# Source layout of long statements in the sync, GpSimd, scalar, tensor and vector programs of a fused LSTM and demodulated-linear kernel

A Trainium2 kernel in raw Bass, reviewed for correctness before it was run.

## The reference

~~~python
import numpy as np
import jax
import jax.numpy as jnp
def _softmax(x, axis=-1):
    return jax.nn.softmax(x, axis=axis)
def _gelu(x):
    return jax.nn.gelu(x, approximate=True)
def _silu(x):
    return jax.nn.silu(x)
def _sigmoid(x):
    return jax.nn.sigmoid(x)
def _layernorm(x, axis=-1, eps=1e-05):
    m = jnp.mean(x, axis=axis, keepdims=True)
    v = jnp.var(x, axis=axis, keepdims=True)
    return (x - m) / jnp.sqrt(v + eps)
def _scatter_add(tgt, idx, src, axis=0):
    return tgt.at[idx].add(src)
def _segment_sum(src, seg, n):
    return jax.ops.segment_sum(src, seg, n)
kernel_name = 'mk_cond_resid_d2_seqx_r4_0dcb30'
def setup_inputs(seed: int=0):
    np.random.seed(seed)
    _w = jnp.asarray
    def _rec_inputs():
        import jax
        import jax.numpy as jnp
        _rk = jax.random.key(seed)
        x = -0.000125 + 0.9999 * jax.random.normal(jax.random.fold_in(_rk, 1), (2, 1024, 256), jnp.float32)
        _lenS = 1024 - jax.random.randint(jax.random.fold_in(_rk, 7), (2,), 0, max(1, 1024 // 4) + 1, jnp.int32)
        _lenS2 = 1024 - jax.random.randint(jax.random.fold_in(_rk, 8), (2,), 0, max(1, 1024 // 4) + 1, jnp.int32)
        cond_1024 = -0.00493535 + 1.00056 * jax.random.normal(jax.random.fold_in(_rk, 11), (2, 256), jnp.float32)
        return (x, cond_1024)
    x, cond_1024 = _rec_inputs()
    def _L0_cond_setup():
        import jax, jax.numpy as jnp
        import numpy as np
        N, T, D, H = (64, 128, 256, 256)
        def lstm_scan(x, h0, Wx, Wh, b):
            xW = jnp.einsum('ntd,dg->ntg', x, Wx) + b
            Hdim = h0.shape[1]
            c0 = jnp.zeros_like(h0)
            def step(carry, xw_t):
                prev_h, prev_c = carry
                a = xw_t + prev_h @ Wh
                i = jax.nn.sigmoid(a[:, :Hdim])
                f = jax.nn.sigmoid(a[:, Hdim:2 * Hdim])
                o = jax.nn.sigmoid(a[:, 2 * Hdim:3 * Hdim])
                g = jnp.tanh(a[:, 3 * Hdim:])
                next_c = f * prev_c + i * g
                next_h = o * jnp.tanh(next_c)
                return ((next_h, next_c), next_h)
            _, hs = jax.lax.scan(step, (h0, c0), jnp.swapaxes(xW, 0, 1))
            return jnp.swapaxes(hs, 0, 1)
        key = jax.random.key(seed)
        k1, k2, k3, k4 = jax.random.split(key, 4)
        x = jax.random.normal(k1, (N, T, D), dtype=jnp.float32)
        h0 = jax.random.normal(k2, (N, H), dtype=jnp.float32)
        Wx = jax.random.normal(k3, (D, 4 * H), dtype=jnp.float32) / np.sqrt(D)
        Wh = jax.random.normal(k4, (H, 4 * H), dtype=jnp.float32) / np.sqrt(H)
        b = jnp.zeros((4 * H,), dtype=jnp.float32)
        return {'x': x, 'h0': h0, 'Wx': Wx, 'Wh': Wh, 'b': b}
    _L0_cond_all = _L0_cond_setup()
    _L0_cond_in = {k: v for k, v in _L0_cond_all.items() if k in ('Wx', 'Wh', 'b')}
    del _L0_cond_all
    def _L1_cond_setup():
        import jax, jax.numpy as jnp
        import numpy as np
        IN_FEATURES = 256
        OUT_FEATURES = 256
        BATCH = 32
        SEQ = 256
        EPS = 1e-08
        key = jax.random.key(seed)
        k1, k2, k3 = jax.random.split(key, 3)
        Efou = jax.random.normal(k1, (BATCH, SEQ, IN_FEATURES), dtype=jnp.float32)
        y = jax.random.normal(k2, (BATCH, IN_FEATURES), dtype=jnp.float32)
        weight = jax.random.normal(k3, (IN_FEATURES, OUT_FEATURES), dtype=jnp.float32)
        return {'Efou': Efou, 'y': y, 'weight': weight}
    _L1_cond_all = _L1_cond_setup()
    _L1_cond_in = {k: v for k, v in _L1_cond_all.items() if k in ('weight',)}
    del _L1_cond_all
    return {'x': x, 'cond_1024': cond_1024, 'L0_cond_Wx': _L0_cond_in['Wx'], 'L0_cond_Wh': _L0_cond_in['Wh'], 'L0_cond_b': _L0_cond_in['b'], 'L1_cond_weight': _L1_cond_in['weight']}
def reference(x, cond_1024, L0_cond_Wx, L0_cond_Wh, L0_cond_b, L1_cond_weight):
    import jax
    import jax.numpy as jnp
    def _L0_cond_ref(x, h0, Wx, Wh, b):
        import jax, jax.numpy as jnp
        import numpy as np
        N, T, D, H = (64, 128, 256, 256)
        def lstm_scan(x, h0, Wx, Wh, b):
            xW = jnp.einsum('ntd,dg->ntg', x, Wx) + b
            Hdim = h0.shape[1]
            c0 = jnp.zeros_like(h0)
            def step(carry, xw_t):
                prev_h, prev_c = carry
                a = xw_t + prev_h @ Wh
                i = jax.nn.sigmoid(a[:, :Hdim])
                f = jax.nn.sigmoid(a[:, Hdim:2 * Hdim])
                o = jax.nn.sigmoid(a[:, 2 * Hdim:3 * Hdim])
                g = jnp.tanh(a[:, 3 * Hdim:])
                next_c = f * prev_c + i * g
                next_h = o * jnp.tanh(next_c)
                return ((next_h, next_c), next_h)
            _, hs = jax.lax.scan(step, (h0, c0), jnp.swapaxes(xW, 0, 1))
            return jnp.swapaxes(hs, 0, 1)
        return lstm_scan(x, h0, Wx, Wh, b)
    def _L1_cond_ref(Efou, y, weight):
        import jax, jax.numpy as jnp
        import numpy as np
        IN_FEATURES = 256
        OUT_FEATURES = 256
        BATCH = 32
        SEQ = 256
        EPS = 1e-08
        scale = 1.0 / np.sqrt(np.float32(weight.shape[0]))
        ys = y * scale
        d = jax.lax.rsqrt(jnp.einsum('bi,io->bo', ys * ys, weight * weight) + EPS)
        out = jnp.einsum('bsi,io->bso', Efou * ys[:, None, :], weight) * d[:, None, :]
        return out
    x = x + _L0_cond_ref(x, cond_1024, L0_cond_Wx, L0_cond_Wh, L0_cond_b)
    x = x + _L1_cond_ref(x, cond_1024, L1_cond_weight)
    return x
_drawn_inputs = setup_inputs
def setup_inputs(seed=0):
    import zlib
    import numpy as np
    out = dict(_drawn_inputs(seed))
    spreads = {'L0_cond_b': (0.0, 0.1)}
    factors = {}
    for name, (base, spread) in spreads.items():
        noise = np.random.default_rng([zlib.crc32(name.encode()), seed]).standard_normal(out[name].shape)
        drawn = base * np.exp(spread * noise) if base else spread * noise
        out[name] = jnp.asarray(drawn.astype(out[name].dtype))
    for name, factor in factors.items():
        out[name] = (out[name] * factor).astype(out[name].dtype)
    return out
~~~

## The kernel before

This version passed the check below.

~~~python
import concourse.bass as bass
from concourse import mybir
from contextlib import ExitStack
P = 128
EPS = 1e-8
F32 = mybir.dt.float32
ACT = mybir.ActivationFunctionType
ALU = mybir.AluOpType
def build(nc, x, cond, Wx, Wh, b, w, out):
    B, SEQ, D = x.shape
    K = D // P
    G = 4
    Q = P // G
    T = 8
    ROWS = T * B
    SETS = 2
    NB = 8
    BODY = NB * T
    R = BODY
    NBODY = SEQ // BODY
    I_, F_, O_, G_ = range(G)
    NU, NF = 3 * B, 2 * B
    NT = NU + NF + B
    SEL = ([(3 * bb + 1, G_, bb) for bb in range(B)] + [(3 * bb + 2, I_, bb) for bb in range(B)]
           + [(NU + 2 * bb + 1, F_, bb) for bb in range(B)] + [(NU + NF + bb, O_, bb) for bb in range(B)])
    C0 = 3
    CELL_COLS = 16
    SCAN1_OUT = slice(C0, C0 + 2 * NU - 1, 2)
    SCAN2_IN = slice(C0 + 1, C0 + 1 + 3 * NF - 2, 3)
    CELL_IN = slice(C0 + 1, C0 + 1 + 6 * B - 5, 6)
    XSTEP = 1
    YSTEPS = list(range(2, 8))
    YDONE = YSTEPS[-1] + 1
    PRODUCTS = 2
    HEAD = 64
    PIECE = 64
    PIECES = P // PIECE
    HC = 2 * K
    ctx = ExitStack()
    with ctx:
        def sb(name, shape):
            return ctx.enter_context(nc.sbuf_tensor(name, shape, F32))
        def sem(name):
            return ctx.enter_context(nc.semaphore(name))
        wx_sb = sb("wx_sb", [P, K, G * D])
        wh_sb = sb("wh_sb", [P, K, G * D])
        bias_sb = sb("bias_sb", [P, G * D])
        ones = sb("ones", [P, Q])
        ident = sb("ident", [P, P])
        sel = sb("sel", [P, T, NT])
        xin = sb("xin", [P, D])
        xT = sb("xT", [P, K, SEQ + R, B])
        xblk = sb("xblk", [P, SETS, K, T, B])
        hst = sb("hst", [P, SETS, K, T * (Q + B)])
        xh = sb("xh", [P, K, B, R])
        gates = sb("gates", [P, K, P])
        scan1_add = sb("scan1_add", [P, NU])
        cell = sb("cell", [P, K, CELL_COLS])
        warmed = sb("warmed", [P, 1])
        tanhc = sb("tanhc", [P, K, B])
        condT = sb("condT", [P, K, B])
        ysq = sb("ysq", [P, K, B])
        yscale = sb("yscale", [P, K, B])
        w_sb = sb("w_sb", [P, K, D])
        wsq = sb("wsq", [P, K, D])
        demod = sb("demod", [P, B, D])
        wmod = sb("wmod", [P, B, K, D])
        ores = sb("ores", [P, NBODY + 1, D])
        pA = [[ctx.enter_context(nc.psum_tensor(f"pA{s}{j}", [P, 512], F32)) for j in range(K)] for s in range(SETS)]
        pT = [ctx.enter_context(nc.psum_tensor(f"pT{j}", [P, 512], F32)) for j in range(K)]
        pX = [ctx.enter_context(nc.psum_tensor(f"pX{s}", [P, 512], F32)) for s in range(2)]
        x_loaded, cond_loaded, w_loaded, wx_loaded, wh_loaded, bias_loaded, out_written = (sem(n) for n in (
            "x_loaded", "cond_loaded", "w_loaded", "wx_loaded", "wh_loaded", "bias_loaded", "out_written"))
        buffers_zeroed, ident_zeroed, ident_ready, operands_ready = (sem(n) for n in (
            "buffers_zeroed", "ident_zeroed", "ident_ready", "operands_ready"))
        ys_ready, squares_ready, demod_summed, demod_added, demod_rooted, demod_ready, wmod_ready = (sem(n) for n in (
            "ys_ready", "squares_ready", "demod_summed", "demod_added", "demod_rooted", "demod_ready", "wmod_ready"))
        x_transposed, xT_ready, xblk_ready, block_filled = (sem(n) for n in (
            "x_transposed", "xT_ready", "xblk_ready", "block_filled"))
        xh_ready, result_summed, result_ready = (sem(n) for n in ("xh_ready", "result_summed", "result_ready"))
        sums_ready = [sem(f"sums_ready{j}") for j in range(K)]
        sigmoids_ready = [sem(f"sigmoids_ready{j}") for j in range(K)]
        gates_transposed = [sem(f"gates_transposed{j}") for j in range(K)]
        u_ready = [sem(f"u_ready{j}") for j in range(K)]
        cell_ready = [sem(f"cell_ready{j}") for j in range(K)]
        cells_kept = sem("cells_kept")
        tanh_ready = [sem(f"tanh_ready{j}") for j in range(K)]
        h_ready = [sem(f"h_ready{j}") for j in range(K)]
        block = ctx.enter_context(nc.Block())
        def chunk(q, j):
            return slice(q * D + j * P, q * D + (j + 1) * P)
        def hcols(ls, j):
            blk, t = divmod(ls, T)
            return hst[:, blk % SETS, j, (Q + B) * t:(Q + B) * t + B]
        @block.sync
        def _(sp):
            def load(body):
                for bb in range(B):
                    sp.dma_start(xin[bb * R:(bb + 1) * R, :], x[bb, bass.ds(body * R, R), :]).then_inc(x_loaded, 16)
            def store(body):
                for bb in range(B):
                    sp.dma_start(out[bb, bass.ds(body * R, R), :],
                                 ores[bb * R:(bb + 1) * R, bass.ds(body + 1, 1), :].rearrange("p o d -> p (o d)")).then_inc(out_written, 16)
            load(0)
            sp.dma_start(w_sb[:, :, :], w.rearrange("(k p) o -> p k o", p=P)).then_inc(w_loaded, 16)
            sp.dma_start(wx_sb[:, :, :], Wx.rearrange("(k p) g -> p k g", p=P)).then_inc(wx_loaded, 16)
            for body in (1, 2):
                sp.wait_ge(x_transposed, K * body)
                load(body)
            with sp.Fori(1, NBODY - 2) as it:
                sp.wait_ge(x_transposed, it * K + 2 * K)
                load(it + 2)
                sp.wait_ge(result_ready, it + 1)
                store(it - 1)
            sp.wait_ge(x_transposed, NBODY * K)
            load(NBODY - 1)
            for body in range(NBODY - 3, NBODY):
                sp.wait_ge(result_ready, body + 2)
                store(body)
            sp.wait_ge(out_written, 16 * B * NBODY)
        @block.gpsimd
        def _(pool):
            pool.memset(ident[:, :], 0.0).then_inc(ident_zeroed, 1)
            pool.wait_ge(ident_zeroed, 1)
            pool.affine_select(out=ident[:, :], in_=ident[:, :], compare_op=ALU.not_equal, fill=1.0,
                               base=0, pattern=[[-1, P]], channel_multiplier=1).then_inc(ident_ready, 1)
            for n in range(HC):
                pool.memset(xh[:, n // 2, :, n % 2 * (R // 2):(n % 2 + 1) * (R // 2)], 0.0).then_inc(xh_ready, 1)
            pool.wait_ge(xT_ready, K)
            pool.tensor_copy(xblk[:, 0, :, :, :], xT[:, :, 0:T, :]).then_inc(xblk_ready, 1)
            with pool.Fori(0, NBODY) as it:
                for n in range(NB):
                    st = n % SETS
                    blk = it * NB + n
                    pool.wait_ge(block_filled, blk + 1)
                    pool.wait_ge(xh_ready, blk * HC + HC)
                    if n == NB - 1:
                        pool.wait_ge(xT_ready, it * K + 2 * K)
                    pool.tensor_copy(xblk[:, 1 - st, :, :, :], xT[:, :, bass.ds((it * NB + (n + 1)) * T, T), :]).then_inc(xblk_ready, 1)
                    for j in range(K):
                        pool.wait_ge(h_ready[j], (it * NB + (n + 1)) * T + 1)
                    if n == 0:
                        pool.wait_ge(result_summed, it + 1)
                    for j in range(K):
                        diag = [hst[:, m, j, :].rearrange("p (t c) -> p t c", c=Q + B)[:, :, 0:B] for m in range(SETS)]
                        xhj = xh[:, j, :, n * T:(n + 1) * T].rearrange("p b t -> p t b")
                        pool.tensor_tensor(xhj[:, 0:T - 1, :], xblk[:, st, j, 0:T - 1, :],
                                           diag[st][:, 1:T, :], ALU.add).then_inc(xh_ready, 1)
                        pool.tensor_tensor(xhj[:, T - 1:T, :], xblk[:, st, j, T - 1:T, :],
                                           diag[1 - st][:, 0:1, :], ALU.add).then_inc(xh_ready, 1)
        @block.scalar
        def _(act):
            for bb in range(B):
                act.dma_start(condT[:, :, bb], cond[bb, :].rearrange("(k p) -> p k", p=P),
                              allow_slow_non_contiguous=True).then_inc(cond_loaded, 16)
            act.wait_ge(buffers_zeroed, 1)
            act.dma_start(bias_sb[0:1, :], b.rearrange("(a n) -> a n", a=1)).then_inc(bias_loaded, 16)
            act.dma_start(wh_sb[:, :, :], Wh.rearrange("(k p) g -> p k g", p=P)).then_inc(wh_loaded, 16)
            act.wait_ge(demod_added, 1)
            act.activation(demod[:, :, :], demod[:, :, :], ACT.Sqrt).then_inc(demod_rooted, 1)
            act.activation(warmed[:, :], ones[:, 0:1], ACT.Sigmoid)
            def result(slot):
                act.wait_ge(result_summed, slot + 1)
                act.activation(ores[:, bass.ds(slot, 1), :].rearrange("p o d -> p (o d)"), pX[0][:, 0:D], ACT.Copy).then_inc(result_ready, 1)
            with act.Fori(0, NBODY) as it:
                i = it * BODY
                for ls in range(BODY):
                    st, t = divmod(ls, T)
                    st %= SETS
                    for j in range(K):
                        act.wait_ge(sums_ready[j], i + (ls + 1))
                        for lo in range(0, P, PIECE):
                            act.activation(gates[:, j, lo:lo + PIECE], pA[st][j][:, lo:lo + PIECE], ACT.Sigmoid).then_inc(sigmoids_ready[j], 1)
                    for j in range(K):
                        act.wait_ge(cell_ready[j], i + (ls + 1))
                        act.activation(tanhc[:, j, :], pT[j][:, NT + 1:NT + NF:2], ACT.Tanh, scale=2.0).then_inc(tanh_ready[j], 1)
                    if ls == YDONE:
                        result(it)
            result(NBODY)
        @block.tensor
        def _(pe):
            def transposes(k):
                pe.transpose(pX[1][:, k * P:(k + 1) * P], xin[:, k * P:(k + 1) * P], ident[:, :]).then_inc(x_transposed, 1)
            pe.wait_ge(ident_ready, 1)
            pe.wait_ge(x_loaded, 16 * B)
            for k in range(K):
                transposes(k)
            pe.wait_ge(squares_ready, 1)
            for bb in range(B):
                for k in range(K):
                    last = pe.matmul(pX[0][:, bb * D:(bb + 1) * D], ysq[:, k, bb:bb + 1].broadcast_to([P, P]), wsq[:, k, :],
                                     start=(k == 0), stop=(k == K - 1))
            last.then_inc(demod_summed, 1)
            def filler(bank):
                pe.matmul(pX[bank][0:Q, 3 * P:4 * P], ones[:, :], wh_sb[:, 0, 0:P], start=True, stop=True)
            def fill(st, j, part):
                for q in range(G):
                    if part == 0:
                        last = pe.matmul(pA[st][j][q * Q:(q + 1) * Q, 0:P], ones[:, :], bias_sb[:, chunk(q, j)], start=True, stop=False, skip_group_check=True)
                    else:
                        last = pe.matmul(pA[st][j][q * Q:q * Q + ROWS, 0:P], xblk[:, st, part - 1, :, :],
                                         wx_sb[:, part - 1, chunk(q, j)], start=False, stop=False, skip_group_check=True)
                return last
            FILLS = [(j, part) for j in range(K) for part in range(1 + K)]
            def rec(st, t, j, k, lo=0, hi=P):
                M = B * (t + 1)
                for q in range(G):
                    last = pe.matmul(pA[st][j][q * Q:q * Q + M, lo:hi], hst[:, st, k, Q * t:Q * t + M],
                                     wh_sb[:, k, q * D + j * P + lo:q * D + j * P + hi],
                                     start=False, stop=True, skip_group_check=True)
                return last
            pe.wait_ge(operands_ready, 4)
            pe.wait_ge(xblk_ready, 1)
            for j, part in FILLS:
                last = fill(0, j, part)
            last.then_inc(block_filled, 1)
            for _ in range(24):
                filler(1)
            LAYER = ([(k, wmod, lo) for k in range(K) for lo in range(0, D, P)] + [(k, ident, k * P) for k in range(K)])
            def layer(n):
                k, what, lo = LAYER[n]
                for bb in range(B):
                    rhs = ident[:, :] if what is ident else wmod[:, bb, k, lo:lo + P]
                    last = pe.matmul(pX[0][bb * R:(bb + 1) * R, lo:lo + P], xh[:, k, bb, :], rhs, start=(n == 0),
                                     stop=(n == len(LAYER) - 1), skip_group_check=True)
                if n == len(LAYER) - 1:
                    last.then_inc(result_summed, 1)
            with pe.Fori(0, NBODY) as it:
                i = it * BODY
                for ls in range(BODY):
                    blk, t = divmod(ls, T)
                    st = blk % SETS
                    pe.wait_ge(h_ready[0], i + (ls + 1))
                    rec(st, t, 0, 0)
                    rec(st, t, 1, 0, 0, HEAD)
                    pe.wait_ge(h_ready[1], i + (ls + 1))
                    rec(st, t, 0, 1).then_inc(sums_ready[0], 1)
                    rec(st, t, 1, 0, HEAD, P)
                    pe.wait_ge(cells_kept, i + (ls + 1))
                    rec(st, t, 1, 1).then_inc(sums_ready[1], 1)
                    for j in range(K):
                        for n in range(PIECES):
                            lo = n * PIECE
                            pe.wait_ge(sigmoids_ready[j], (i + ls) * PIECES + (n + 1))
                            last = pe.matmul(pT[j][lo:lo + PIECE, 0:NT], gates[:, j, lo:lo + PIECE], sel[:, t, :], start=True, stop=True)
                        last.then_inc(gates_transposed[j], 1)
                    work = 0
                    n = t - (T - len(FILLS))
                    if n >= 0:
                        work = 1
                        if n == 0:
                            pe.wait_ge(xblk_ready, it * NB + (blk + 2))
                        last = fill(1 - st, *FILLS[n])
                        if n == len(FILLS) - 1:
                            last.then_inc(block_filled, 1)
                    if ls == XSTEP:
                        pe.wait_ge(x_loaded, it * (16 * B) + 2 * 16 * B)
                        for k in range(K):
                            transposes(k)
                    if ls in YSTEPS:
                        work += 1
                        if ls == YSTEPS[0]:
                            pe.wait_ge(xh_ready, it * (NB * HC) + HC)
                        layer(YSTEPS.index(ls))
                    for _ in range(PRODUCTS - work):
                        filler(0 if ls < YSTEPS[0] else 1)
            pe.wait_ge(xh_ready, (NBODY * NB + 1) * HC)
            for n in range(len(LAYER)):
                layer(n)
        @block.vector
        def _(dve):
            dve.memset(bias_sb[:, :], 0.0).then_inc(buffers_zeroed, 1)
            dve.memset(ones[:, :], 1.0).then_inc(operands_ready, 1)
            dve.memset(hst[:, :, :, :], 0.0).then_inc(buffers_zeroed, 1)
            dve.memset(sel[:, :, :], 0.0).then_inc(buffers_zeroed, 1)
            dve.memset(cell[:, :, :], 0.0).then_inc(buffers_zeroed, 1)
            dve.memset(scan1_add[:, :], 0.0).then_inc(buffers_zeroed, 1)
            dve.wait_ge(buffers_zeroed, 5)
            dve.memset(scan1_add[:, 0:NU:3], 1.0)
            dve.memset(scan1_add[:, 1:NU:3], -0.5)
            dve.wait_ge(ident_ready, 1)
            for n, q, bb in SEL:
                dve.tensor_copy(sel[:, :, n], ident[:, q * Q + bb:q * Q + ROWS:B])
            def untangle(k, row):
                dve.wait_ge(x_transposed, row // R * K + K)
                dve.tensor_copy(xT[:, k, bass.ds(row, R), :].rearrange("p t b -> p b t"),
                                pX[1][:, k * P:(k + 1) * P].rearrange("p (b t) -> p b t", b=B)).then_inc(xT_ready, 1)
            for k in range(K):
                untangle(k, 0)
            dve.wait_ge(cond_loaded, 16 * B)
            dve.tensor_scalar(yscale[:, :, :], condT[:, :, :], 1.0 / D ** 0.5, None, ALU.mult).then_inc(ys_ready, 1)
            dve.wait_ge(ys_ready, 1)
            dve.tensor_tensor(ysq[:, :, :], yscale[:, :, :], yscale[:, :, :], ALU.mult)
            dve.wait_ge(w_loaded, 16)
            dve.tensor_tensor(wsq[:, :, :], w_sb[:, :, :], w_sb[:, :, :], ALU.mult).then_inc(squares_ready, 1)
            g_cols = slice(G_ * D, (G_ + 1) * D)
            dve.wait_ge(bias_loaded, 16)
            dve.tensor_scalar(bias_sb[:, g_cols], bias_sb[:, g_cols], 2.0, None, ALU.mult).then_inc(operands_ready, 1)
            dve.wait_ge(wx_loaded, 16)
            dve.tensor_scalar(wx_sb[:, :, g_cols], wx_sb[:, :, g_cols], 2.0, None, ALU.mult).then_inc(operands_ready, 1)
            dve.wait_ge(wh_loaded, 16)
            dve.tensor_scalar(wh_sb[:, :, g_cols], wh_sb[:, :, g_cols], 2.0, None, ALU.mult).then_inc(operands_ready, 1)
            dve.wait_ge(demod_summed, 1)
            dve.tensor_scalar(demod[:, :, :], pX[0][:, :].rearrange("p (b d) -> p b d", b=B), EPS, None,
                              ALU.add).then_inc(demod_added, 1)
            dve.wait_ge(demod_rooted, 1)
            dve.reciprocal(demod[:, :, :], demod[:, :, :]).then_inc(demod_ready, 1)
            dve.wait_ge(demod_ready, 1)
            for bb in range(B):
                for k in range(K):
                    dve.scalar_tensor_tensor(out=wmod[:, bb, k, :], in0=w_sb[:, k, :], scalar=yscale[:, k, bb:bb + 1],
                                             in1=demod[:, bb, :], op0=ALU.mult, op1=ALU.mult).then_inc(wmod_ready, 1)
            dve.wait_ge(wmod_ready, B * K)
            dve.memset(tanhc[:, :, :], 0.0).then_inc(cells_kept, 1)
            for j in range(K):
                dve.tensor_copy(hcols(0, j), condT[:, j, :]).then_inc(h_ready[j], 1)
            with dve.Fori(0, NBODY) as it:
                i = it * BODY
                for ls in range(BODY):
                    blk, t = divmod(ls, T)
                    if t == T - 1:
                        dve.wait_ge(xh_ready, it * (NB * HC) + (blk + 1) * HC)
                    for step, j in (("u", 0), ("cell", 0), ("u", 1), ("h", 0), ("cell", 1), ("keep", 0), ("h", 1), ("keep", 1)):
                        if step == "u":
                            dve.wait_ge(gates_transposed[j], i + (ls + 1))
                            dve.tensor_tensor_scan(cell[:, j, SCAN1_OUT], pT[j][:, 0:NU], scan1_add[:, :], 0.0,
                                                   ALU.mult, ALU.add).then_inc(u_ready[j], 1)
                        elif step == "cell":
                            dve.wait_ge(u_ready[j], i + (ls + 1))
                            dve.tensor_tensor_scan(pT[j][:, NT:NT + NF], pT[j][:, NU:NU + NF],
                                                   cell[:, j, SCAN2_IN], 0.0, ALU.mult, ALU.add).then_inc(cell_ready[j], 1)
                        elif step == "keep":
                            dve.wait_ge(cell_ready[j], i + (ls + 1))
                            keep = dve.tensor_copy(cell[:, j, CELL_IN], pT[j][:, NT + 1:NT + NF:2])
                            if j == K - 1:
                                keep.then_inc(cells_kept, 1)
                        else:
                            dve.wait_ge(tanh_ready[j], i + (ls + 1))
                            dve.tensor_tensor(hcols(ls + 1, j), tanhc[:, j, :], pT[j][:, NU + NF:NT], ALU.mult).then_inc(h_ready[j], 1)
                    if ls == XSTEP + 1:
                        for k in range(K):
                            untangle(k, (it + 1) * R)
_INS = ['x', 'cond_1024', 'L0_cond_Wx', 'L0_cond_Wh', 'L0_cond_b', 'L1_cond_weight']
_OUTS = [((2, 1024, 256), 'float32')]
def kernel(**inputs):
    import numpy as _np
    import concourse.bacc as _bacc
    from concourse import mybir as _mybir
    from concourse.bass_utils import run_bass_kernel_spmd as _run
    nc = _bacc.Bacc("TRN2", target_bir_lowering=False, num_devices=1)
    arrays, args = {}, []
    for name in _INS:
        a = _np.ascontiguousarray(inputs[name])
        arrays[f"in_{name}_dram"] = a
        args.append(nc.dram_tensor(f"in_{name}_dram", a.shape, _mybir.dt.from_np(a.dtype), kind="ExternalInput").ap())
    for i, (shape, dtype) in enumerate(_OUTS):
        dt = _mybir.dt.from_np(_np.dtype(dtype))
        args.append(nc.dram_tensor(f"out_{i}_dram", shape, dt, kind="ExternalOutput").ap())
    build(nc, *args)
    r = _run(nc, [arrays], core_ids=[0])
    got = tuple(r.results[0][f"out_{i}_dram"] for i in range(len(_OUTS)))
    return got[0]
~~~

## The change

The edit wraps statements that ran past the line limit, in all five engine programs of the recurrent kernel. Each operand, keyword argument and semaphore increment is meant to stay where it was. The instruction streams, the step order on the vector engine and the semaphore counts should be those of the earlier version, with source that is easier to read.

~~~diff
--- before.py
+++ after.py
@@ -99,9 +99,10 @@
                     sp.dma_start(xin[bb * R:(bb + 1) * R, :], x[bb, bass.ds(body * R, R), :]).then_inc(x_loaded, 16)
             def store(body):
                 for bb in range(B):
                     sp.dma_start(out[bb, bass.ds(body * R, R), :],
-                                 ores[bb * R:(bb + 1) * R, bass.ds(body + 1, 1), :].rearrange("p o d -> p (o d)")).then_inc(out_written, 16)
+                                 ores[bb * R:(bb + 1) * R, bass.ds(body + 1, 1), :].rearrange("p o d -> p (o d)")
+                                 ).then_inc(out_written, 16)
             load(0)
             sp.dma_start(w_sb[:, :, :], w.rearrange("(k p) o -> p k o", p=P)).then_inc(w_loaded, 16)
             sp.dma_start(wx_sb[:, :, :], Wx.rearrange("(k p) g -> p k g", p=P)).then_inc(wx_loaded, 16)
             for body in (1, 2):
@@ -135,9 +136,10 @@
                     pool.wait_ge(block_filled, blk + 1)
                     pool.wait_ge(xh_ready, blk * HC + HC)
                     if n == NB - 1:
                         pool.wait_ge(xT_ready, it * K + 2 * K)
-                    pool.tensor_copy(xblk[:, 1 - st, :, :, :], xT[:, :, bass.ds((it * NB + (n + 1)) * T, T), :]).then_inc(xblk_ready, 1)
+                    pool.tensor_copy(xblk[:, 1 - st, :, :, :],
+                                     xT[:, :, bass.ds((it * NB + (n + 1)) * T, T), :]).then_inc(xblk_ready, 1)
                     for j in range(K):
                         pool.wait_ge(h_ready[j], (it * NB + (n + 1)) * T + 1)
                     if n == 0:
                         pool.wait_ge(result_summed, it + 1)
@@ -160,21 +162,24 @@
             act.activation(demod[:, :, :], demod[:, :, :], ACT.Sqrt).then_inc(demod_rooted, 1)
             act.activation(warmed[:, :], ones[:, 0:1], ACT.Sigmoid)
             def result(slot):
                 act.wait_ge(result_summed, slot + 1)
-                act.activation(ores[:, bass.ds(slot, 1), :].rearrange("p o d -> p (o d)"), pX[0][:, 0:D], ACT.Copy).then_inc(result_ready, 1)
+                act.activation(ores[:, bass.ds(slot, 1), :].rearrange("p o d -> p (o d)"), pX[0][:, 0:D],
+                               ACT.Copy).then_inc(result_ready, 1)
             with act.Fori(0, NBODY) as it:
                 i = it * BODY
                 for ls in range(BODY):
                     st, t = divmod(ls, T)
                     st %= SETS
                     for j in range(K):
                         act.wait_ge(sums_ready[j], i + (ls + 1))
                         for lo in range(0, P, PIECE):
-                            act.activation(gates[:, j, lo:lo + PIECE], pA[st][j][:, lo:lo + PIECE], ACT.Sigmoid).then_inc(sigmoids_ready[j], 1)
+                            act.activation(gates[:, j, lo:lo + PIECE], pA[st][j][:, lo:lo + PIECE],
+                                           ACT.Sigmoid).then_inc(sigmoids_ready[j], 1)
                     for j in range(K):
                         act.wait_ge(cell_ready[j], i + (ls + 1))
-                        act.activation(tanhc[:, j, :], pT[j][:, NT + 1:NT + NF:2], ACT.Tanh, scale=2.0).then_inc(tanh_ready[j], 1)
+                        act.activation(tanhc[:, j, :], pT[j][:, NT + 1:NT + NF:2], ACT.Tanh,
+                                       scale=2.0).then_inc(tanh_ready[j], 1)
                     if ls == YDONE:
                         result(it)
             result(NBODY)
         @block.tensor
@@ -195,9 +200,10 @@
                 pe.matmul(pX[bank][0:Q, 3 * P:4 * P], ones[:, :], wh_sb[:, 0, 0:P], start=True, stop=True)
             def fill(st, j, part):
                 for q in range(G):
                     if part == 0:
-                        last = pe.matmul(pA[st][j][q * Q:(q + 1) * Q, 0:P], ones[:, :], bias_sb[:, chunk(q, j)], start=True, stop=False, skip_group_check=True)
+                        last = pe.matmul(pA[st][j][q * Q:(q + 1) * Q, 0:P], ones[:, :], bias_sb[:, chunk(q, j)],
+                                         start=True, stop=False, skip_group_check=True)
                     else:
                         last = pe.matmul(pA[st][j][q * Q:q * Q + ROWS, 0:P], xblk[:, st, part - 1, :, :],
                                          wx_sb[:, part - 1, chunk(q, j)], start=False, stop=False, skip_group_check=True)
                 return last
@@ -241,9 +247,10 @@
                     for j in range(K):
                         for n in range(PIECES):
                             lo = n * PIECE
                             pe.wait_ge(sigmoids_ready[j], (i + ls) * PIECES + (n + 1))
-                            last = pe.matmul(pT[j][lo:lo + PIECE, 0:NT], gates[:, j, lo:lo + PIECE], sel[:, t, :], start=True, stop=True)
+                            last = pe.matmul(pT[j][lo:lo + PIECE, 0:NT], gates[:, j, lo:lo + PIECE], sel[:, t, :],
+                                             start=True, stop=True)
                         last.then_inc(gates_transposed[j], 1)
                     work = 0
                     n = t - (T - len(FILLS))
                     if n >= 0:
@@ -319,9 +326,10 @@
                 for ls in range(BODY):
                     blk, t = divmod(ls, T)
                     if t == T - 1:
                         dve.wait_ge(xh_ready, it * (NB * HC) + (blk + 1) * HC)
-                    for step, j in (("u", 0), ("cell", 0), ("u", 1), ("h", 0), ("cell", 1), ("keep", 0), ("h", 1), ("keep", 1)):
+                    for step, j in (("u", 0), ("cell", 0), ("u", 1), ("h", 0), ("cell", 1), ("keep", 0), ("h", 1),
+                                    ("keep", 1)):
                         if step == "u":
                             dve.wait_ge(gates_transposed[j], i + (ls + 1))
                             dve.tensor_tensor_scan(cell[:, j, SCAN1_OUT], pT[j][:, 0:NU], scan1_add[:, :], 0.0,
                                                    ALU.mult, ALU.add).then_inc(u_ready[j], 1)
@@ -335,9 +343,10 @@
                             if j == K - 1:
                                 keep.then_inc(cells_kept, 1)
                         else:
                             dve.wait_ge(tanh_ready[j], i + (ls + 1))
-                            dve.tensor_tensor(hcols(ls + 1, j), tanhc[:, j, :], pT[j][:, NU + NF:NT], ALU.mult).then_inc(h_ready[j], 1)
+                            dve.tensor_tensor(hcols(ls + 1, j), tanhc[:, j, :], pT[j][:, NU + NF:NT],
+                                              ALU.mult).then_inc(h_ready[j], 1)
                     if ls == XSTEP + 1:
                         for k in range(K):
                             untangle(k, (it + 1) * R)
 _INS = ['x', 'cond_1024', 'L0_cond_Wx', 'L0_cond_Wh', 'L0_cond_b', 'L1_cond_weight']
~~~

## The check

The check is the build for the chip, then a run in the instruction-level simulator with its race detector on. The run must end, and the outputs must be finite and agree with the reference within bounds. The ways it can end:

A. it passes
B. a data race: two accesses to the same memory (SBUF, PSUM or DRAM) that nothing orders, a PSUM bank conflict among them
C. a semaphore race: a wait that different increments can meet, or an increment or clear that is not ordered with a wait and can change what the wait sees
D. deadlock or hang: instructions wait on each other for ever, whether the build finds the cycle, the simulator stops, or the run times out
E. NaN or inf turns up in an output or on the way
F. wrong values: finite, but they differ from the reference by more than the check allows
G. a read of memory that was never written or still holds another tile's data, or an access out of bounds
H. the build refuses the kernel: no space, an operand or instruction that the hardware rules do not allow, or a check of the builder such as low-precision accumulation
I. the chip stops the program with an error

## The review, before the run

The earlier version passed, so the first question is whether any emitted instruction differs. Every hunk was compared token by token.

**Hunks**
- `store`: the closing parenthesis of `sp.dma_start(` moves to its own line before `.then_inc(out_written, 16)`. The increment still attaches to the DMA and not to the `rearrange` result, and it stays inside `for bb`.
- `pool.tensor_copy(xblk[:, 1 - st, ...], xT[...])`: same two operands, same `xblk_ready` increment.
- `result`, the sigmoid and the tanh: `ACT.Copy`, `ACT.Sigmoid` and `ACT.Tanh, scale=2.0` remain arguments of the activation. The sigmoid increment is still inside the `lo` loop, so each step adds two.
- `fill`, part 0: `start=True, stop=False, skip_group_check=True` are all kept.
- `pT` matmul: `start=True, stop=True` are kept, and `last.then_inc(gates_transposed[j], 1)` is still outside the `n` loop.
- Vector step tuple: the eight pairs are u0, cell0, u1, h0, cell1, keep0, h1, keep1 in both versions.
- `h` product: same operands, `ALU.mult`, `h_ready[j]`.

The hunk offsets add up (+1, +2, +5, +6, +7, +8, +9), so no unlisted line moved.

**Place that deserves the least trust: the step tuple.** Its order carries the PSUM safety.
- After cell0, the scalar engine reads `pT[0]` for tanh while the vector engine is on u1 in `pT[1]`. h0 waits for `tanh_ready[0]`.
- After cell1, the scalar engine reads `pT[1]` while keep0 reads `pT[0]`. h1 waits for `tanh_ready[1]`, and keep1 follows it. The Trainium skill's PSUM page counts even read against read in one bank and quadrant as a collision, so keep1 before h1 would be a fault. The order is intact.
- PE rewrites `pT[0]` only after a chain of `h_ready[1]`, `sums_ready[0]` and `sigmoids_ready[0]`. keep0 precedes h1 on the vector engine.
- PE rewrites `pT[1]` only after `cells_kept`, which keep1 raises. The first wait, for 1, is met by the `tanhc` memset.

**Counts, with NBODY=16, K=2, B=2, BODY=64**
- `x_loaded`: 17 body loads of 32 give 544. PE's last wait is 15*32+64 = 544.
- `x_transposed`: each reload of `xin` waits for the previous transposes. The last wait is 16*K = 32 out of 34 increments.
- `result_ready`: 17 increments. `store(15)` waits for 17 and reads `ores` slot 16 of 17.
- `out_written`: 16*2*16 = 512, the final wait.
- `xblk_ready`: 1+128 = 129. The last wait is 15*8+7+2 = 129.
- `block_filled`: 1+128. The pool engine's last wait is 128.
- `xh_ready`: 4+128*4 = 516. PE's closing wait is 129*4 = 516.
- `sigmoids_ready[j]`: two per step, matching `(i + ls) * PIECES + (n + 1)`.

**Reuse and bounds**
- `xblk[1-st]` is overwritten only after `block_filled` and the pool's own `xh_ready` wait.
- `gates[j]` is rewritten after the next `sums_ready[j]`, which PE raises after its reads of `gates`.
- `pX[0]` is read by the scalar engine at step 8 and next written by PE's filler in the following trip, many semaphore hops later.
- `xT` has SEQ+R = 1088 rows, and the last `untangle` writes 1024 to 1087.
- `pT` uses columns 0 to 15 of 512.

**Operands, fills and numerics** are unchanged. The scans and the `h` product each have only one PSUM input. The zeroing memsets of `hst`, `bias_sb`, `cell` and `xh` are untouched. The doubled g columns and the `-0.5` scan term are the same.

No suspicion stays open. What remains is a misread character in a wrapped line.

A 97%, B 0.7%, C 0.4%, D 0.5%, E 0.1%, F 0.5%, G 0.2%, H 0.5%, I 0.1%

Forecast: A.

## The result

The version passed the check.

## Which parts matter

Each of these was run through the same check:

- the change without its part at lines 164 to 176 (from `act.activation(ores[:, bass.ds(slot, 1), :].rearrange("p o d -> p (o d`) of the kernel before: passed the check
- the change without its part at lines 199 to 199 (from `last = pe.matmul(pA[st][j][q * Q:(q + 1) * Q, 0:P], ones[:, :], bias_s`) of the kernel before: passed the check
- the change without its part at lines 245 to 245 (from `last = pe.matmul(pT[j][lo:lo + PIECE, 0:NT], gates[:, j, lo:lo + PIECE`) of the kernel before: passed the check

## Why

The change only breaks long statements over more lines. In each hunk the operands, the keyword arguments and the `.then_inc(...)` are the same before and after. The hunk offsets (+1, +2, +5, +6, +7, +8) match the added lines, so no line was added or dropped outside the printed hunks. The five instruction streams are therefore those of the version that had already passed. The safety of each risky place comes from text that the wraps left as it was.

**Vector step order.** The tuple still reads u0, cell0, u1, h0, cell1, keep0, h1, keep1.
- The scalar engine's tanh reads `pT[j]` after `cell_ready[j]`. The vector engine next touches that bank in the h step, after `dve.wait_ge(tanh_ready[j], i + (ls + 1))`. Both keeps come after their own h, so they too fall behind that wait.
- Moving `("keep", 1)` before `("h", 1)` would put the vector copy and the scalar tanh on `pT[1]` with nothing ordering them. That order was not run.
- PE rewrites `pT[1]` only after `pe.wait_ge(cells_kept, i + (ls + 1))`, which keep1 raises. It rewrites `pT[0]` after `h_ready[1]`, which follows keep0 on the vector engine, and then through `sums_ready[0]` and `sigmoids_ready[0]`.

**Sigmoid increments.** The wrapped activation keeps its `.then_inc(sigmoids_ready[j], 1)` inside `for lo in range(0, P, PIECE)`. Two pieces give two increments per step, as `(i + ls) * PIECES + (n + 1)` expects. One increment per step would leave PE waiting for ever. This slip was not run.

**Matmul flags.** The bias fill keeps `start=True`, so each new block overwrites the old sums in `pA`. Without that overwrite, a later block's bias would be added to the sums of an earlier block in the same bank. The `pT` matmul keeps `start=True, stop=True`, and `last.then_inc(gates_transposed[j], 1)` stays outside the piece loop, one per step. No such slip was run.

**Tanh scale.** `scale=2.0` is still an argument of the activation. The first scan's `-0.5` term keeps the cell at half size, so losing the factor would give wrong values (not run).

**Store.** The `)` at the start of the new line closes `sp.dma_start(`, so the increment attaches to the DMA. It stays inside `for bb`. The total is 16 bodies × 2 batches × 16 = 512, the value of `sp.wait_ge(out_written, 16 * B * NBODY)`.

**Loads and results.** Loads of `x` number 17, each adding 32, for 544. PE's last wait is 15 × 32 + 64 = 544. `result_ready` receives 17 increments, and the last store waits for 17.

**Runs with a part left out.** Three versions, each with one wrapped part restored to its old form, also passed: the scalar-engine statements, the bias fill and the `pT` matmul. That agrees with an edit that changes nothing, and it shows that none of these parts is needed for the pass. The wraps in `store`, the pool copy, the step tuple and the h product were not run separately. For them the explanation rests on comparing the text. The emitted instructions of the two versions are not shown either.

## On a chip

No chip run is shown. The code orders its shared PSUM banks with semaphores rather than timing, but the Trainium skill's PSUM page says that a collision on a chip ends with status 1004 and mostly wrong read data, so an ordering the simulator modelled too kindly could surface there. The skill's "ScalarE: Activation LUTs" page adds that the functions are table approximations with per-function error budgets, and no run above shows the size of that error over 1024 recurrent steps.

## The review in hindsight

The forecast of A was right. The deciding step was "Every hunk was compared token by token", backed by the hunk offsets, which show that no line was added or dropped outside the printed hunks. The review then chose the step tuple as the place deserving least trust. That fits, because the order of its eight pairs, with the `tanh_ready[j]` wait in the h step, keeps the vector engine's keep copies off a bank the scalar engine is reading.

Its counts hold when worked again: 544 for `x_loaded`, 512 for `out_written`, 129 for `xblk_ready`, 516 for `xh_ready`.

One step is looser than the rest: `pX[0]` is said to be next written "many semaphore hops later", with no line quoted. The chain can be named. `result(it)` comes at step 8 on the scalar engine, ahead of that engine's later sigmoids. PE waits for those through `sigmoids_ready[j]` before it reaches the next trip's `filler(0 if ls < YSTEPS[0] else 1)` with bank 0. The conclusion stands.

## What to carry to other kernels

When a change claims to alter layout only, compare each wrapped statement argument by argument. Check which call each `.then_inc` attaches to and which loop it sits in, and use the hunk offsets to confirm that no line was added or dropped elsewhere. Give most care to ordered lists that drive emission, such as a tuple of steps: their order can be what keeps two engines off one PSUM bank and quadrant, where even two reads at the same time collide.
